# A change to a kernel

A Trainium2 kernel in raw Bass. Each change is traced through the code before it is run; then its result is given, and at the end why.

## The inputs

From the reference program:

~~~python
kernel_name = 'mk_gnn_preln_d2_gnn_r8_6cdd21'
~~~

The reference program's inputs, by name, type and shape:

~~~text
x: float32 [6250, 128]
src: int32 [206250]
dst: int32 [206250]
L0_gnn_W1: float32 [128, 128]
L0_gnn_b1: float32 [128]
L0_gnn_W2: float32 [128, 128]
L0_gnn_b2: float32 [128]
L0_gnn_ln1_g: float32 [128]
L0_gnn_ln1_b: float32 [128]
L0_gnn_ln2_g: float32 [128]
L0_gnn_ln2_b: float32 [128]
L0_gnn_ei_w1: float32 [256, 64]
L0_gnn_ei_b1: float32 [64]
L0_gnn_ei_w2: float32 [64, 64]
L0_gnn_ei_b2: float32 [64]
L0_gnn_eu_w1: float32 [320, 128]
L0_gnn_eu_b1: float32 [128]
L0_gnn_eu_w2: float32 [128, 64]
L0_gnn_eu_b2: float32 [64]
L0_gnn_lne_g: float32 [64]
L0_gnn_lne_b: float32 [64]
L0_gnn_ew_w: float32 [64, 1]
L0_gnn_ew_b: float32 [1]
L1_gnn_W: float32 [256, 128]
L1_gnn_b: float32 [128]
~~~

## The kernel

This version passes the check below. Parts that the changes do not touch are left out, as marked.

~~~python
import concourse.bass as bass
from concourse import mybir
from contextlib import ExitStack
F32 = mybir.dt.float32
I32 = mybir.dt.int32
BF16 = mybir.dt.bfloat16
F16 = mybir.dt.float16
ALU = mybir.AluOpType
ACT = mybir.ActivationFunctionType
AXX = mybir.AxisListType.X
ds = bass.ds
SP = mybir.EngineType.SP
# ... lines 13 to 15 left out
def build(nc, x, src, dst, W1, b1, W2, b2, ln1_g, ln1_b, ln2_g, ln2_b, ei_w1, ei_b1, ei_w2, ei_b2,
# ... lines 17 to 44 left out
    CELLS = NT * CW
# ... lines 46 to 56 left out
    def done(i):
        return i + 1 + CREDIT
    ctx = ExitStack()
    with ctx:
# ... lines 61 to 169 left out
        cell_ids = sb("cell_ids", [P, CELLS + 1], F16)
        part_ids = sb("part_ids", [P, P], BF16)
# ... lines 172 to 241 left out
        s_acc = sem("acc_added")
        s_stage = sem("tile_staged")
# ... lines 244 to 256 left out
        s_staged = sem("sums_staged")
# ... lines 258 to 298 left out
        all_sems = [s_load, s_store, s_pool, s_dve, s_act, s_pe, s_idx, *sum(s_gat, []), *sum(s_win, []), s_hotT, s_hot, s_hotd, s_t,
                    s_relu, s_u, s_urelu, s_z, s_zcp, s_sum, s_acc, s_stage, s_sig, s_sqrt, s_kept,
                    *sum(s_keep, []), s_sq, s_oh, s_look, s_pick, s_w, s_hit, s_built, s_count, s_prod, s_staged, s_fold, s_pads, s_dsts, s_srcs, *s_x,
# ... lines 302 to 376 left out
        with nc.Block() as block:
# ... lines 378 to 571 left out
            def _(dve):
# ... lines 573 to 578 left out
                nc.vector.tensor_copy(cell_ids[:, :], cells_i)
                nc.vector.tensor_copy(part_ids[:, :], parts_i)
# ... lines 581 to 1044 left out
                                             scale=-1.0).then_inc(s_sq, 1)
                        act.wait_ge(s_sq, done(i))
                        act.wait_ge(s_z, done(i - U))
                        nc.scalar.activation(hotT3[:, u, :], apart, ACT.Relu,
                                             bias=1.0, scale=-1.0).then_inc(s_hotT, 1)
                        if firsts is not None:
                            windows_of(it + 1, 1 - par, u, firsts)
                    def root_of(it):
                        act.wait_ge(s_dve, it * LINKS + 4)
                        nc.scalar.activation(v16[:, :], v16[:, :], ACT.Sqrt, bias=eps_ln[:, 0:1]).then_inc(s_sqrt, 1)
                    def weights_of(it):
                        if update:
                            act.wait_ge(s_dve, it * LINKS + 8)
                        else:
                            act.wait_ge(s_zcp, done(it * U + U - 1))
                        act.wait_ge(s_kept, done(it - 1))
                        act.wait_ge(s_hotd, done(it - 1))
                        nc.scalar.activation(wts[:, :], zl16[:, :], ACT.Sigmoid, bias=(zb if update else ewl)[:, 0:1],
                                             scale=-1.0 if update else 1.0).then_inc(s_sig, 1)
                    def relus(it, u):
                        i = it * U + u
                        act.wait_ge(s_t, done(i))
                        act.wait_ge(s_z, done(i - 2))
                        nc.scalar.activation(tT[0:ED, u, :], pt[u % 2][0:ED, :], ACT.Relu
                                             ).then_inc(s_relu, 1)
                        act.wait_ge(s_u, done(i))
                        nc.scalar.activation(uT[:, u % 2, :], pu[u % 2][:, :], ACT.Relu,
                                             bias=eub1[:, 0:1]).then_inc(s_urelu, 1)
                    def step(it, par, k, first, left=3):
                        if not update and left > 1:
                            firsts = bases_of(ACTE, it + 1)
                        if not update and left > 2:
                            next_firsts = bases_of(ACTE, it + 2)
                        if update and left > 2:
                            firsts = bases_of(ACTE, it + 2)
                        for u in range(U):
                            if not update and u + 2 < U:
                                hotT_by_distance(it, par, k, u + 2, firsts if left > 1 else None)
                            elif not update and left > 1:
                                hotT_by_distance(it + 1, 1 - par, k + par, u + 2 - U, next_firsts if left > 2 else None)
                            if update:
                                relus(it, u)
                            if update and left > 2:
                                windows_of(it + 2, par, u, firsts)
                            if update and u == 0 and not first:
                                root_of(it - 1)
                            if u == 2 and not first:
                                weights_of(it - 1)
                    act.preload_act_table(ACT.Sigmoid)
                    first_windows(0, 0)
                    if update:
                        first_windows(1, 1)
                    else:
                        firsts = bases_of(ACTE, 1)
                        hotT_by_distance(0, 0, 0, 0, firsts)
                        hotT_by_distance(0, 0, 0, 1, firsts)
                    step(0, 0, 0, True)
                    with act.Fori(0, (STEPS - 3) // 2) as q:
                        step(2 * q + 1, 1, q, False)
                        step(2 * q + 2, 0, q + 1, False)
                    step(STEPS - 2, 1, STEPS // 2 - 1, False, 2)
                    step(STEPS - 1, 0, STEPS // 2, False, 1)
                    if update:
                        root_of(STEPS - 1)
                    weights_of(STEPS - 1)
            end_stage()
            with nc.Block() as block:
                @block.vector
                def _(dve):
                    link = chain(dve, s_dve)
                    link(nc.vector.tensor_scalar(tmpb[:, :], rel[:, :], iota_row[:, 0:1], None, ALU.is_ge))
                    link(nc.vector.scalar_tensor_tensor(tmpb[:, :], rel[:, :], iota_row[:, WIN - 1:WIN], tmpb[:, :],
                                                        ALU.is_le, ALU.mult))
                    link(nc.vector.tensor_tensor(tmpb[:, :], tmpb[:, :], rawz[:, :], ALU.mult))
                    link(nc.vector.tensor_tensor(ew[:, :], ew[:, :], tmpb[:, :], ALU.add))
                    next_windows(dve, link)
            end_stage()
        def sum_kept_round(x_again=False):
            looked = [pt[0], pt[1], pu[0], pu[1]]
            parts_bank, fold_bank = pz, pd
# ... lines 1125 to 1130 stand in the diff
                return i + 1 + 3 * CREDIT
            def two_by_two(eng, step):
                step(0, 0, 0, 0, STEPS)
                with eng.Fori(0, (STEPS - 3) // 2) as q:
                    step(2 * q + 1, 1, q, 1, STEPS)
                    step(2 * q + 2, 0, q + 1, 1, STEPS)
                step(STEPS - 2, 1, (STEPS - 3) // 2, 1, 2)
                step(STEPS - 1, 0, (STEPS - 1) // 2, 1, 1)
            with nc.Block() as block:
                @block.sync
                def _(sp):
                    def load(it, par):
                        for q in range(PAIRS):
                            sp.wait_ge(s_sq, done(it * PAIRS + q - 2 * PAIRS))
                            for h in range(2):
                                sp.dma_start(srcp_row[h * HP:(h + 1) * HP, par * PAIRS + q, :],
                                             srcp_d[ds((it * U + 2 * q + h) * GE, GE)].rearrange("(o e) -> o e", o=1)
                                             .broadcast_to([HP, GE])).then_inc(s_win[par][q], 16)
                        for u in range(U):
                            i = it * U + u
                            sp.wait_ge(s_sum, sums_to(i - 2 * U))
                            sp.dma_start(rows_kept[:, par, u, :], kept_d[ds(i, 1), :, :].rearrange("o p f -> (o p) f")
                                         ).then_inc(s_gat[par][u], 16)
                    def step(it, par, k, before, left):
                        if left > 1:
                            load(it + 1, 1 - par)
                    load(0, 0)
                    if x_again:
                        sp.wait_ge(s_pads, 1)
                        x_parts(sp, x, 0, NT, s_x[0], True)
                    two_by_two(sp, step)
                    if x_again:
                        sp.wait_ge(s_x[0], X_PARTS[0])
                @block.scalar
                def _(act):
                    act.preload_act_table(ACT.Relu)
                    for s_ in (s_sq, s_oh, s_stage, s_staged):
                        act.sem_inc(s_, CREDIT)
                    def one_hots(it, par, k):
                        for q in range(PAIRS):
                            n = it * PAIRS + q
                            slot = par * PAIRS + q
                            act.wait_ge(s_win[par][q], 32 * (k + 1))
                            act.wait_ge(s_oh, done(n - 1))
                            nc.scalar.activation(dist, srcp_row[:, slot, :], ACT.Square,
                                                 bias=neg_p[:, 0:1]).then_inc(s_sq, 1)
                            act.wait_ge(s_sq, done(n))
                            act.wait_ge(s_look, looked_to(2 * (n - 2 * PAIRS) + 1))
                            nc.scalar.activation(hotp[:, slot, :], dist, ACT.Relu,
                                                 bias=1.0, scale=-1.0).then_inc(s_oh, 1)
                    def stage_parts(it, par):
                        act.wait_ge(s_sum, sums_to(it * U + U - 1))
                        act.wait_ge(s_fold, done(it - 2))
                        nc.scalar.activation(parts[:, par, :], parts_bank[par][:, 0:U * D], ACT.Copy).then_inc(s_stage, 1)
                    def stage_folded(it, par):
                        act.wait_ge(s_fold, done(it))
                        act.wait_ge(s_acc, done((it - 2) * U + U - 1 + U))
                        nc.scalar.activation(folded[:, par, :], fold_bank[par][:, 0:U * SW], ACT.Copy).then_inc(s_staged, 1)
                    def step(it, par, k, before, left):
                        if before:
                            stage_parts(it - 1, 1 - par)
                        if left > 2:
                            one_hots(it + 2, par, k + 1)
                        if before:
                            stage_folded(it - 1, 1 - par)
                    one_hots(0, 0, 0)
                    one_hots(1, 1, 0)
                    two_by_two(act, step)
                    stage_parts(STEPS - 1, 0)
                    stage_folded(STEPS - 1, 0)
                @block.tensor
                def _(pe):
                    pe.sem_inc(s_sum, SUMS)
                    pe.sem_inc(s_look, 3 * CREDIT)
                    pe.sem_inc(s_fold, CREDIT)
                    def look(it, par):
                        for q in range(PAIRS):
                            n = it * PAIRS + q
                            pe.wait_ge(s_oh, done(n))
                            pe.wait_ge(s_pick, done(it * U + 2 * q + 1 - U))
                            v = hotp[:, par * PAIRS + q, :].rearrange("n (j p) -> n j p", j=SUB)
                            for j in range(SUB):
                                for k in range(3):
                                    for h in range(2):
                                        mm = nc.tensor.matmul(looked[2 * q + h][:, j * HT:(j + 1) * HT],
                                                              v[h * HP:(h + 1) * HP, j, :],
                                                              dinv_h3[h * HP:(h + 1) * HP, k, :],
                                                              start=(k == 0), stop=(k == 2))
                                        if j == SUB - 1 and k == 2:
                                            mm.then_inc(s_look, 1)
                    def sums(it, par, k):
                        pe.wait_ge(s_hot, done(it))
                        pe.wait_ge(s_stage, done(it - 2))
                        for u in range(U):
                            pe.wait_ge(s_gat[par][u], 16 * (k + 1))
                            for j in range(SUB):
                                nc.tensor.matmul(parts_bank[par][j * SW:(j + 1) * SW, u * D:(u + 1) * D],
                                                 hotw[:, par, :, u * SUB + j],
                                                 rows_kept[:, par, u, j * D:(j + 1) * D],
                                                 start=True, stop=True).then_inc(s_sum, 1)
                    def fold_windows(it, par):
                        pe.wait_ge(s_stage, done(it))
                        pe.wait_ge(s_staged, done(it - 2))
                        for u in range(U):
# ... lines 1235 to 1246 stand in the diff
                @block.vector
                def _(dve):
                    link = chain(dve, s_dve)
                    for s_ in (s_hot, s_pick, s_w, s_hit):
                        dve.sem_inc(s_, CREDIT)
                    link(nc.vector.tensor_scalar(rel_h, rel[:, :], s_off[:, 0:1], 2.0 * SW, ALU.subtract, ALU.min))
                    def window_hits(it):
                        dve.wait_ge(s_hot, done(it - 1))
                        nc.vector.tensor_tensor(win_hit, sw_ids,
                                                rel_h[:, ds(it * NS, NS)].unsqueeze(1).broadcast_to([P, SW, NS]),
                                                ALU.is_equal).then_inc(s_hit, 1)
                    def pick(it, u):
                        i = it * U + u
                        dve.wait_ge(s_look, looked_to(it * U + u // 2 * 2 + 1))
                        dve.wait_ge(s_w, done(it - 1))
                        for j in range(SUB):
                            last = nc.vector.scalar_tensor_tensor(
                                junk[:, u * SUB + j, :], iota_t[:, :], srct[:, ds(i * SUB + j, 1)],
                                looked[u][:, j * HT:(j + 1) * HT], ALU.is_equal, ALU.mult,
                                accum_out=wd[:, u * SUB + j:u * SUB + j + 1])
                        last.then_inc(s_pick, 1)
                    def weigh(it):
                        dve.wait_ge(s_pick, done(it * U + U - 1))
                        nc.vector.tensor_tensor(wr[:, :], wd[:, :], ew[:, ds(it * NS, NS)], ALU.mult).then_inc(s_w, 1)
                    def hot_of(it, par):
                        dve.wait_ge(s_w, done(it))
                        dve.wait_ge(s_hit, done(it))
                        dve.wait_ge(s_sum, sums_to((it - 2) * U + U - 1))
                        nc.vector.tensor_tensor(hotw[:, par, :, :], win_hit,
                                                wr[:, :].unsqueeze(1).broadcast_to([P, SW, NS]),
                                                ALU.mult).then_inc(s_hot, 1)
                    def step(it, par, k, before, left):
                        window_hits(it)
                        for u in range(U):
                            pick(it, u)
                        weigh(it)
                        hot_of(it, par)
                    two_by_two(dve, step)
                @block.gpsimd
                def _(pool):
                    if x_again:
                        nc.gpsimd.memset(x_sb[96:P, REST:NT, :], 0.0).then_inc(s_pads, 1)
                    pool.sem_inc(s_acc, CREDIT + U)
                    def step(it, par, k, before, left):
                        pool.wait_ge(s_staged, done(it))
                        firsts = bases_of(POOL, it)
                        for u in range(U):
                            i = it * U + u
                            a = acc[:, ds(firsts[u], SW)]
                            pool.wait_ge(s_acc, done(i - 1 + U))
                            nc.gpsimd.tensor_tensor(a, a, folded[:, par, u * SW:(u + 1) * SW],
                                                    ALU.add).then_inc(s_acc, 1)
                    two_by_two(pool, step)
            end_stage()
            with nc.Block() as block:
                @block.vector
                def _(dve):
                    nc.vector.tensor_scalar(s_off[:, :], s_off[:, :], float(SW), None, ALU.add)
                    nc.vector.tensor_scalar(base_sb[:, 0:G], base_sb[:, 0:G], SW, NPAD, ALU.add, ALU.min)
            end_stage()
        def count_round():
            built = [[pt[0], pt[1]], [pu[0], pu[1]]]
            halves = ((0, CT), (CT, NT))
            code = tmpb
            with nc.Block() as block:
                @block.vector
                def _(dve):
                    link = chain(dve, s_dve)
                    dve.sem_inc(s_hit, CREDIT)
                    link(nc.vector.tensor_scalar(rawz[:, :], rel[:, :], 0.0, None, ALU.is_ge))
                    link(nc.vector.scalar_tensor_tensor(rawz[:, :], rel[:, :], float(CW - 1), rawz[:, :],
                                                        ALU.is_le, ALU.mult))
                    link(nc.vector.tensor_tensor(code[:, :], srct[:, :], rel[:, :], ALU.add))
                    link(nc.vector.tensor_tensor(code[:, :], code[:, :], rawz[:, :], ALU.mult))
                    with dve.Fori(0, CB) as b:
                        for g in range(CG):
                            i = b * CG + g
                            dve.wait_ge(s_built, done(i - 2))
                            for j in range(2):
                                nc.vector.tensor_scalar(hit_p[:, g % 2, j, :], part_ids[:, :],
                                                        ew[:, ds(i * 2 + j, 1)], None, ALU.is_equal)
                                last = nc.vector.tensor_scalar(hit_c[:, g % 2, j, :], cell_ids[:, :],
# ... lines 1329 to 1331 left out
                def _(pe):
# ... lines 1333 to 1343 left out
                    def product(b, par, t0, t1):
                        if t0 == 0:
                            pe.wait_ge(s_count, done(b * CG + CG - 1))
                            pe.wait_ge(s_staged, done(b - 2))
# ... lines 1348 to 1366 left out
                def _(act):
                    act.preload_act_table(ACT.Copy)
                    act.sem_inc(s_count, CREDIT)
                    act.sem_inc(s_staged, CREDIT)
# ... lines 1371 to 1377 left out
                    def stage_sums(b, par):
                        act.wait_ge(s_prod, done(b))
                        act.wait_ge(s_acc, done((b - 2) * CG + CG - 1 + CG))
                        nc.scalar.activation(staged_sums[:, par, :], pz[par][:, 0:CN], ACT.Copy).then_inc(s_staged, 1)
# ... lines 1382 to 1395 left out
                def _(pool):
                    pool.sem_inc(s_acc, CREDIT + CG)
                    def batch(b, par):
                        pool.wait_ge(s_staged, done(b))
# ... lines 1400 to 1456 left out
        def fetch_acc(pool, c, staged_):
# ... lines 1458 to 1460 left out
            nc.gpsimd.tensor_copy(tiles(staged_[:, c % 2, :], n), acc_tiles[:, a:a + n, :]).then_inc(s_stage, 1)
        def multiply_acc(pe, c, staged_, weight):
            n = CHUNKS[c][1]
            pe.wait_ge(s_stage, c + 1)
# ... lines 1465 to 1620 left out
        def finish_second():
            staged_, turned_, rest_, lanes, (mean_, gap_, var_, rstd_, shift_, *_) = room(area)
            code = tmpb
            with nc.Block() as block:
                @block.gpsimd
                def _(pool):
# ... lines 1627 to 1649 left out
                    pool.wait_ge(s_stage, NC)
# ... lines 1651 to 1881 left out
        def transpose_project(source, weight=None, width=D, into=None, add=False, to_acc=False):
# ... lines 1883 to 1889 left out
            with nc.Block() as block:
                @block.tensor
                def _(pe):
# ... lines 1893 to 1895 left out
                    def turn(b, par, n):
                        pe.wait_ge(s_stage, done(b))
# ... lines 1898 to 1942 left out
                def _(act):
                    act.sem_inc(s_act, CREDIT)
                    act.sem_inc(s_stage, CREDIT)
                    act.preload_act_table(ACT.Copy)
                    def fetch(b, par, n):
                        act.wait_ge(s_pe, done(b - 2))
                        act.nop(nofuse=True)
                        nc.scalar.activation(slots(staged[:, par, :], n), source[:, ds(b * TB, n), :],
                                             ACT.Copy).then_inc(s_stage, 1)
# ... lines 1952 to 2046 left out
~~~

## The check

Each version is built for the chip and then run in the instruction-level simulator with its race detector on. The run must end, and the outputs must be finite and agree with the reference within bounds. A version can fail by a data race, a semaphore race, a deadlock, NaN or inf, wrong values, a read of memory that it has not written, or a refusal by the build. The simulator fills memory that was never written with NaN and refuses most reads of bytes that still belong to an earlier tile.

## Change 1, to the kernel above

~~~diff
--- before.py
+++ after.py
@@ -1125,6 +1125,7 @@
             NS = U * SUB
             PAIRS = U // 2
             SUMS = 2 * U * SUB
+            WARM = 256
             def sums_to(i):
                 return SUB * (i + 1) + SUMS
             def looked_to(i):
@@ -1235,12 +1236,18 @@
                             mm = nc.tensor.matmul(fold_bank[par][:, u * SW:(u + 1) * SW], parts[:, par, u * D:(u + 1) * D],
                                                   fold, start=True, stop=True)
                         mm.then_inc(s_fold, 1)
+                    def keep_busy(par):
+                        for _ in range(3):
+                            nc.tensor.matmul(fold_bank[par][:, 256:256 + WARM], part_ids[:, :], cell_ids[:, 0:WARM],
+                                             start=True, stop=True)
                     def step(it, par, k, before, left):
                         if left > 1:
                             look(it + 1, 1 - par)
+                        keep_busy(0)
                         sums(it, par, k)
                         if before:
                             fold_windows(it - 1, 1 - par)
+                        keep_busy(1)
                     look(0, 0)
                     two_by_two(pe, step)
                     fold_windows(STEPS - 1, 0)
~~~

### Trace

1. The hunks.
 - Hunk 1: `WARM = 256`, a Python constant in `sum_kept_round`.
 - Hunk 2a: `keep_busy(par)`, three matmuls into `fold_bank[par][:, 256:512]`, with `part_ids` [P, P] BF16 stationary and `cell_ids[:, 0:256]` F16 moving. It has no wait and no increment.
 - Hunk 2b: `keep_busy(0)` between `look` and `sums`.
 - Hunk 2c: `keep_busy(1)` at the end of the PE step, after `fold_windows`. The bank is fixed by a literal, not by the step's parity.

2. Operand legality. Both inputs are SBUF tensors of 2-byte floats, and the output is in PSUM with 256 fp32 columns, 1 KiB at byte 1024, ending at byte 2048 of a bank. That fits one bank if `pd[par]` is a full bank; its allocation is left out. `cell_ids` has `CELLS + 1` columns with `CELLS = NT * CW`; NT and CW are left out, so the bound of 256 cannot be formed. No printed line contradicts it.

3. Are the inputs written first? `nc.vector.tensor_copy(cell_ids[:, :], cells_i)` and the matching `part_ids` line are in an earlier block, and `count_round` reads both in a block of its own. The call order of the rounds is left out. The printed lines give no sign of an unwritten read.

4. Does the warm output spoil folded data? Fold output occupies columns `0:U*SW`. `looked` has four entries indexed by u, so U is 4. `parts_bank[par][j * SW:(j + 1) * SW, ...]` stacks SUB blocks in 128 partitions. With at least two blocks, SW is at most 64 and `U*SW` at most 256, so the columns are disjoint from 256:512. SUB itself is left out.

5. Do the written bits matter? By the Trainium skill's PSUM page, `start=True` clears the bits of the whole bank over the written quadrants, but not the data. Every fold matmul is itself `start=True, stop=True`, so no sum is open in that bank. PE matmuls complete in program order, so a warm matmul cannot cut into a fold. Values would survive on this count.

6. Who else uses these banks? ACT does: `nc.scalar.activation(folded[:, par, :], fold_bank[par][:, 0:U * SW], ACT.Copy).then_inc(s_staged, 1)`. The PE side normally guards a rewrite of bank `par` with `pe.wait_ge(s_staged, done(it - 2))` in `fold_windows`. Question: does some wait order each warm write against that read?

7. Trips 0 and 1. PE step 0 warms pd[0], runs sums(0), warms pd[1]; ACT has read neither in this round. PE step 1: look(2), warm pd[0], sums(1), `fold_windows(0, 0)` writing pd[0] and raising s_fold to done(0), then warm pd[1]. ACT step 1: stage_parts(0), one_hots(3), then stage_folded(0, 0), which waits s_fold done(0) and reads pd[0]. The warm writes up to this point precede the fold on PE or touch the other bank.

8. Trip 2, par 0. PE runs look(3, 1), which waits s_oh for n in step 3 and s_pick for step 2. The s_oh increments come from one_hots(3), which ACT issues before stage_folded(0, 0). The picks on DVE depend on s_look and s_w, not on s_staged. Then `keep_busy(0)` writes pd[0]. PE has waited only for s_staged at done(-2) so far; done(0) is not waited until fold_windows(2, 0) in step 3. ACT's read of pd[0] and this PE write are unordered.

9. Same trip, tail. `fold_windows(1, 1)` writes pd[1], and `mm.then_inc(s_fold, 1)` releases ACT. The next PE instructions are the three matmuls of `keep_busy(1)` into pd[1], with nothing between. ACT stage_folded(1, 1) needs s_fold done(1) and s_acc done((-1)*U + U - 1 + U), then reads pd[1]. No semaphore keeps the read after the warm matmuls, or them after the read.

10. Middle and last. Each even step repeats the tail case. In the last step, STEPS - 1 with par 0, fold_windows(STEPS - 2, 1) is followed by keep_busy(1) while ACT stages pd[1]. The final fold_windows(STEPS - 1, 0) has no warm matmul behind it.

11. Do disjoint columns excuse it? The PSUM page says a TensorE write and a ScalarE read in one bank and quadrant collide even at disjoint columns, and that guarding is by bank × quadrant. Both accesses span all four quadrants. The question closes against the change.

12. Deadlock: no wait or count changed, so s_sum, s_fold and s_look keep their totals.

13. Weighing. The unordered same-bank access recurs in every pair of steps and comes before any value effect. The unseen sizes of `pd` and `cell_ids` leave a small chance of a build refusal. The forecast is a PSUM bank conflict between the `keep_busy` matmuls and the `stage_folded` read.

Verdict before the run: it fails with a data race (chance of passing: 8 in 100).

### Result

The version failed with a data race.

~~~text
PsumBankConflict: PSUM bank conflict (core 0): PE WRITE(pd0) and the earlier Activation READ(pd0) both use PSUM bank 6, partitions 0-31, and nothing orders them: the earlier instruction is Activation instruction #1858 and engine PE is only synchronized with Activation instructions through #1857.
Prior Instruction I-3789 : ACT Activation wait:S[acc_added]>=R[Activation_tmp_3786] out=[dt.float32@pieces_set+3624:[[10744, 128], [1, 128]]] in=[dt.float32@pd0_set:[[512, 128], [1, 128]], 0, 1, 0] func=ActivationFunctionType.Copy  update:S[sums_staged]++1
Current Instruction I-4192 :  PE Matmult out=[dt.float32@pd0_set+256:[[512, 128], [1, 256]]] in=[dt.float16@cell_ids_set:[[540, 128], [1, 256]], dt.bfloat16@part_ids_set:[[128, 128], [1, 128]]] start_tensor_calc=True stop_tensor_calc=True tile_size=(128, 128) tile_position=(0, 0) 
~~~

## Trying a fix

Step 8 found it: Activation #1858 (I-3789) is `stage_folded` reading pd0, while `look` synchronizes PE only through #1857; I-4192 is `keep_busy(0)`. Step 9's tail shares the slip. Each burst needs `fold_windows`' own `s_staged` wait and a bank whose fold is still to come.

~~~diff
--- before.py
+++ after.py
@@ -1237,5 +1237,6 @@
                                                   fold, start=True, stop=True)
                         mm.then_inc(s_fold, 1)
-                    def keep_busy(par):
+                    def keep_busy(it, par):
+                        pe.wait_ge(s_staged, done(it - 2))
                         for _ in range(3):
                             nc.tensor.matmul(fold_bank[par][:, 256:256 + WARM], part_ids[:, :], cell_ids[:, 0:WARM],
@@ -1244,9 +1245,9 @@
                         if left > 1:
                             look(it + 1, 1 - par)
-                        keep_busy(0)
+                        keep_busy(it - 1, 1 - par)
                         sums(it, par, k)
                         if before:
                             fold_windows(it - 1, 1 - par)
-                        keep_busy(1)
+                        keep_busy(it, par)
                     look(0, 0)
                     two_by_two(pe, step)
~~~

Both bursts now follow the bank's previous staging read and precede the fold whose `s_fold` increment releases its next read. The added waits need only earlier PE steps: `stage_folded(it - 2)` uses the fold from step it - 1. The lowest threshold is `done(-3)`, already used on `s_pick`, so no deadlock is expected. A later fault hidden behind the bank conflict, or a limit on PE registers, is a small remaining risk. Chance of passing: 91 in 100.

The patched version passed the check.

The run confirms that the patched version, not run on a chip, passes. The patch cures the fault, keeps both bursts and gives up only the literal bank choice. "Each burst needs `fold_windows`' own `s_staged` wait" overstates: `fold_windows(it - 1)` already waits for `s_stage` at done(it - 1), which ACT raises after `stage_folded(it - 2)`. The bank choice is what matters; no run tested it without the waits.

## Why change 1 failed

By the Trainium skill's PSUM page, two engines in one bank and quadrant must be ordered, even at disjoint columns. Before the change, `s_staged` put each fold after its bank's last read, and `s_fold` put the next read after that fold. A run on a chip could go wrong: overlapping accesses raise `PSUM_COLLISION` and colliding reads mostly return wrong data. Not run on a chip.

The trace in hindsight. Step 8 decided it: the even step's `keep_busy(0)` against the read by `stage_folded(0, 0)`. Its pair matches the message's engines, bank and direction; the exact trip is not printed.

Steps 2, 3 and 4 rested on left-out lines. The message settles the sizes in two: the `cell_ids` row is 540 elements, so 256 fit, and a pd0 row is 512. The read spans 128 columns, so with U = 4, SW is 32 and columns 256 to 511 miss the folded sums.

The second race, step 9's `keep_busy(1)` on pd1 right after `fold_windows(1, 1)`, was not reported. The patched version lacks it: the burst at the end of a step goes to the other bank, whose fold is still to come.

To carry over. When filler matmuls are added to a double-buffered PSUM bank, check that each is ordered after the other engine's last read of that bank and before its next one; unused columns give no protection.
